# A change to a kernel

A Trainium2 kernel in raw Bass. Each change is traced through the code before it is run; then its result is given, and at the end why.

## The inputs

The reference program's inputs, by name, type and shape:

~~~text
x: float32 [16, 128, 128]
ctx_1024: float32 [16, 128, 128]
fside_BxSx4_0: float32 [16, 128, 4]
mask_Bx1x1xS2_ik0: int32 [16, 1, 1, 128]
g_xattn: float32 [2]
g_ffn: float32 [2]
L0_xattn_Wq: float32 [1024, 128]
L0_xattn_bq: float32 [1024]
L0_xattn_Wk: float32 [1024, 128]
L0_xattn_bk: float32 [1024]
L0_xattn_Wv: float32 [1024, 128]
L0_xattn_bv: float32 [1024]
L0_xattn_Wo: float32 [128, 1024]
L0_xattn_bo: float32 [128]
L0_xattn_Wg: float32 [16, 8]
L0_xattn_bg: float32 [16]
L0_ffn_router_prob: float32 [4, 256, 4]
L0_ffn_norm_w: float32 [128]
L0_ffn_norm_b: float32 [128]
L0_ffn_q_w: float32 [128, 128]
L0_ffn_q_b: float32 [128]
L0_ffn_k_w: float32 [128, 128]
L0_ffn_k_b: float32 [128]
L0_ffn_v_w: float32 [128, 128]
L0_ffn_v_b: float32 [128]
L0_ffn_o_w: float32 [128, 128]
L0_ffn_o_b: float32 [128]
L1_xattn_Wq: float32 [128, 128]
L1_xattn_bq: float32 [128]
L1_xattn_Wk: float32 [128, 128]
L1_xattn_bk: float32 [128]
L1_xattn_Wv: float32 [128, 128]
L1_xattn_bv: float32 [128]
L1_xattn_Wo: float32 [128, 128]
L1_xattn_bo: float32 [128]
L1_xattn_rel_emb: float32 [257, 16]
L1_ffn_router_w: float32 [8, 128]
L1_ffn_router_b: float32 [8]
L1_ffn_W: float32 [8, 128, 256]
L1_ffn_V: float32 [8, 128, 256]
L1_ffn_W_out: float32 [8, 256, 128]
~~~

## The kernel

This version passes the check below. Parts that the changes do not touch are left out, as marked.

~~~python
import math
from contextlib import ExitStack
import numpy as np
import concourse.bass as bass
from concourse import mybir
F32 = mybir.dt.float32
I32 = mybir.dt.int32
U32 = mybir.dt.uint32
ALU = mybir.AluOpType
ACT = mybir.ActivationFunctionType
AX = mybir.AxisListType
B, S, D = 16, 128, 128
NH, DK = 16, 64
PAIRS = NH * DK // 128
NF, NPF = 8, 16
NC = S // NPF
EPS = 1e-5
GMIN = 1e-6
NEG = -1e30
TWO_PI = 2.0 * math.pi
PI_HI = 6.28125
PI_LO = TWO_PI - PI_HI
ROUND = 1.5 * 2.0 ** 23
PI_SAFE = 3.1415925
NE, HID, CAP = 8, 256, 256
SLOTS = NE * CAP
ROW = D + 3
LAST = B - 1
EARLY = 4
def wait(eng, sem, value):
    if isinstance(value, int) and value <= 0:
        return
    eng.wait_ge(sem, value)
def over_batches(eng, body, tail=1, head=1):
    for b in range(2 * head):
        body(b, b % 2, b, b // 2)
    with eng.Fori(head, B // 2 - tail) as it:
        body(it * 2, 0, None, it)
        body(it * 2 + 1, 1, None, it)
    for b in range(B - 2 * tail, B):
        body(b, b % 2, b, b // 2)
# ... lines 42 to 86 left out
    def at(self, g, par):
        return g if self.NS == 4 else 2 * par + g
    def job_of_v(self, n):
        if isinstance(n, int) and n == 0:
            return 2
        if isinstance(n, int) and n == LAST:
            return LAST * 2 + 1
        return n * 2 + (2 if self.nested else 1)
    def job_of_h(self, n):
        return n if isinstance(n, int) and n < 2 else n * 2 + (-1 if self.nested else 0)
def build_program(nc, A, out, stop=99):
    ctx = ExitStack()
    with ctx:
        def sb(name, shape, dt=F32):
            return ctx.enter_context(nc.sbuf_tensor(name, shape, dt))
        def sem(name):
            return ctx.enter_context(nc.semaphore(name))
        banks = {n: ctx.enter_context(nc.psum_tensor(n, [128, 512], F32))
# ... lines 105 to 110 left out
        X = sb("X", [128, B, D])
# ... lines 112 to 119 left out
        KR = sb("KR", [128, 2, NC * S])
# ... lines 121 to 131 left out
        G = [sb(f"G{i}", [128, NH, S]) for i in range(2)]
# ... lines 133 to 152 left out
        PT = [sb(f"PT{i}", [128, 4, 128]) for i in range(2)]
# ... lines 154 to 175 left out
        NEST, REL = Stage(sem, "nest", 2, 16, True), Stage(sem, "rel", 4, 8, False)
        Eflat = pad[:]
        F, R, E = ([Eflat[:, 1024 * (2 * j + i):1024 * (2 * j + i) + 1024].rearrange("p (c m) -> p c m", c=NC)
                    for i in range(2)] for j in range(3))
        Kb = KR[:, 0, :].rearrange("p (c m) -> p c m", c=NC)
        def unit(i, shape):
            v = Eflat[:, 2048 * i:2048 * i + shape[0] * shape[1]]
            return v.rearrange("p (a m) -> p a m", a=shape[0])
# ... lines 184 to 191 left out
        BM = [unit(2 + i, [NH, 128]) for i in range(2)]
# ... lines 193 to 208 left out
        xg = nc.dram_tensor("slot_rows", (SLOTS, ROW), F32).ap()
# ... lines 210 to 212 left out
        def tile(i):
            return KR[:, i // 8, 128 * (i % 8):128 * (i % 8) + 128]
# ... lines 215 to 251 left out
        GD = 16 * 8
        block = ctx.enter_context(nc.Block())
        def vjob(b, i):
            return 2 + i if isinstance(b, int) and b < 0 else b * 5 + (6 + i)
        def xrow(n):
            return X[:, bass.ds(n, 1), :].rearrange("p a d -> p (a d)")
        def after(st, b, g, par, it):
            return (b, g + 1, par, it) if g < st.NS - 1 else (b + 1, 0, 1 - par, it + par)
        def small_pool(pool, st):
            def std(n, par, s_mv, s_var, s_rstd, mvt, r):
                pool.wait_ge(s_mv, n + 1)
                nc.gpsimd.tensor_tensor(r[:, par:par + 1], mvt[:, par, 1:2], epst[:], ALU.add).then_inc(s_var, 1)
                pool.wait_ge(s_var, n + 1)
                nc.gpsimd.tensor_tensor(r[:, par:par + 1], r[:, par:par + 1], mhalf[:], ALU.pow).then_inc(s_rstd, 1)
            def residual(n, par):
                pool.wait_ge(st.s_tx, n + 1)
                nc.gpsimd.tensor_tensor(tmpx, tmpx, gob, ALU.add).then_inc(st.s_res, 1)
                pool.wait_ge(st.s_res, n * 2 + 1)
                nc.gpsimd.tensor_tensor(xrow(n), xrow(n), tmpx, ALU.add).then_inc(st.s_res, 1)
            def norm_bias(n, par):
                pool.wait_ge(st.s_Ve, st.job_of_h(n) + 1)
                nc.gpsimd.tensor_tensor(hTs[par][:], hTs[par][:], nbT[:], ALU.add).then_inc(st.s_hb, 1)
            def keys(n, par):
                pool.wait_ge(st.s_qke, n + 1)
                if st.nested and isinstance(n, int) and n < 2:
                    pool.wait_ge(s_gd[n], B * GD)
                wait(pool, st.s_S, (n - 1) * st.NS)
                heads = st.K // st.dh
                nc.gpsimd.tensor_tensor(st.KZ[par], k2[par].unsqueeze(1).to_broadcast([128, heads, 128]),
                                        st.hm[:].unsqueeze(2).to_broadcast([128, heads, 128]), ALU.mult).then_inc(st.s_kz, 1)
            def bias(n, par):
                wait(pool, st.s_add, (n - 1) * st.NS)
                nc.gpsimd.tensor_tensor(BM[par], bias1, mneg[:, bass.ds(n, 1), :].to_broadcast([128, NH, 128]),
                                        ALU.add).then_inc(st.s_bm, 1)
# ... lines 286 to 339 left out
            def evict_qk(n, par):
                act.wait_ge(st.s_qk, n + 1)
                scale = D ** -0.5 if st.nested else st.dh ** -0.5
                nc.scalar.activation(q2[par], bA[:, 0:128], ACT.Identity, bias=st.bq[:], scale=scale)
                if not isinstance(n, int) or n >= 2:
                    act.wait_ge(st.s_kz, n - 1)
                nc.scalar.activation(k2[par], bA[:, 128:256], ACT.Identity, bias=st.bk[:]).then_inc(st.s_qke, 1)
            def evict_t(b, g):
                while g < 0:
                    g += st.NS
                    b = b - 1
                u = b * st.NS + g
                act.wait_ge(st.s_T, u + 1)
                wait(act, st.s_Of, u - 1)
                nc.scalar.copy(PT[g % 2][:].rearrange("p j q -> p (j q)"), bP2[g % 2][:, :]).then_inc(st.s_Te, 1)
            def gated(n, par):
                act.wait_ge(st.s_h1, n + 1)
                wait(act, st.s_res, n * 2)
                nc.scalar.activation(tmpx, h1[par], ACT.Identity, scale=gates[:, 1:2]).then_inc(st.s_tx, 1)
            def start(step):
                if st.nested and step == 3:
                    act.wait_ge(st.s_cst, 1)
                    gated(0, 0)
                elif st.nested and step == 4:
                    gated(1, 1)
                elif st.nested and step == 6:
                    gated(2, 0)
                elif step == 7:
                    act.wait_ge(st.s_cst, 1)
                    evict_qk(0, 0)
# ... lines 370 to 393 left out
            def run(follow=None):
                if st.nested:
                    evict_qk(1, 1)
                over_batches(act, body, 2, 1 if st.nested else 3)
                if follow is not None:
                    follow(7)
                evict_t(B, -1)
            return start, run
        def small_dve(dve, st, link, follow=None):
            V_ = nc.vector
            NS = st.NS
# ... lines 405 to 427 left out
            def stats(n, par, src, six, out2, s_st, s_mv):
                V_.bn_stats(six[:, par, :], src).then_inc(s_st, 1)
                dve.wait_ge(s_st, n + 1)
                V_.memset(spare[:, par:par + 1], 0.0)
                V_.bn_aggr(out2[:, par, :], six[:, par, :]).then_inc(s_mv, 1)
            def stats1(n, par):
                stats(n, par, xrow(n), st6, mv, st.s_st, st.s_mv)
            def norm1(n, par, dst, s_done):
                dve.wait_ge(st.s_rstd, n + 1)
                V_.tensor_scalar(dst, xrow(n), mv[:, par, 0:1], rstd[:, par:par + 1], ALU.subtract,
                                 ALU.mult).then_inc(s_done, 1)
            def inner_stats(n, par):
                if not isinstance(n, int) or n >= 2:
                    dve.wait_ge(st.s_tx, n - 1)
                norm1(n, par, h1[par], st.s_h1)
                dve.wait_ge(st.s_h1, n + 1)
                stats(n, par, h1[par], st62, mv2, st.s_st2, st.s_mv2)
            def inner_norm(n, par):
                dve.wait_ge(st.s_rstd2, n + 1)
                if not isinstance(n, int) or n >= 2:
                    dve.wait_ge(st.s_V, st.job_of_h(n - 2) + 1)
                V_.tensor_scalar(hS[par][:], h1[par], mv2[:, par, 0:1], rstd2[:, par:par + 1], ALU.subtract,
                                 ALU.mult).then_inc(st.s_h, 1)
            def evict_h(n, par, job):
                dve.wait_ge(st.s_V, job + 1)
                if not st.nested:
                    V_.tensor_copy(hTs[par][:], bV[:, 0:128]).then_inc(st.s_Ve, 1)
                    return
                V_.tensor_tensor(hTs[par][:], bV[:, 0:128], nwT[:], ALU.mult).then_inc(st.s_Ve, 1)
            def evict_v(par, job):
                dve.wait_ge(st.s_V, job + 1)
                V_.tensor_tensor(V2[par], bV[:, 0:128], st.bv[:], ALU.add).then_inc(st.s_Ve, 1)
            def evict_o(b, g, par):
                while g < 0:
                    g += NS
                    b = b - 1
                    par = 1 - par
                at = st.at(g, par)
                dve.wait_ge(st.s_Of, b * NS + (g + 1))
                dve.wait_ge(st.s_rs, b * NS + (g + 1))
                w = 4 * st.dh
                V_.tensor_tensor(O2[:, w * g:w * g + w].rearrange("p (j d) -> p j d", j=4),
                                 bO[:, 0:w].rearrange("p (j d) -> p j d", j=4),
                                 rs[:, at, :].unsqueeze(2).to_broadcast([128, 4, st.dh]), ALU.mult).then_inc(st.s_Oe, 1)
            def evict_ot(n):
                dve.wait_ge(st.s_ot, n + 1)
                V_.tensor_copy(OT2, bY1[:, 0:128]).then_inc(st.s_ote, 1)
# ... lines 475 to 666 left out
        def small_pe(pe, st, before, follow=None):
            NS = st.NS
            def mm(o, l, r, start=True, stop=True):
                return nc.tensor.matmul(o, l, r, start=start, stop=stop)
            def job_h(n, par, job):
                pe.wait_ge(st.s_h, n + 1)
                wait(pe, st.s_Ve, job)
                nc.tensor.transpose(bV[:, 0:128], hS[par][:], ident[:]).then_inc(st.s_V, 1)
            def source(par):
                return hTs[par] if st.nested else ctxS[par]
            def job_v(n, par, job):
                wait(pe, st.s_Ve, job)
                mm(bV[:, 0:128], source(par)[:], st.W[2][:]).then_inc(st.s_V, 1)
            def job_qk(n, par, hjob, half):
                if st.nested:
                    pe.wait_ge(st.s_hb, n + 1)
                else:
                    pe.wait_ge(st.s_Ve, hjob + 1)
                if not st.nested:
                    pe.wait_ge(st.s_ctx[par], (half + 1) * 16)
                wait(pe, st.s_qke, n)
                mm(bA[:, 0:128], st.W[0][:], hTs[par][:])
                mm(bA[:, 128:256], st.W[1][:], source(par)[:]).then_inc(st.s_qk, 1)
            def job_s(b, g, par):
                u = b * NS + g
                if g == 0:
                    pe.wait_ge(st.s_kz, b + 1)
                wait(pe, st.s_exp if st.nested else st.s_add, u - 1)
                block, at = divmod(g, st.K // (4 * st.dh))
                rows = slice(st.K * block, st.K * block + st.K)
                mm(bS[g % 2][:, :], q2[par][rows, :],
                   st.KZ[par][rows, 4 * at:4 * at + 4, :].rearrange("p h k -> p (h k)")).then_inc(st.s_S, 1)
            def job_t(b, g, par):
                while g < 0:
                    g += NS
                    b = b - 1
                    par = 1 - par
                u = b * NS + g
                pe.wait_ge(st.s_exp, u + 1)
                wait(pe, st.s_Te, u - 1)
                for j in range(4):
                    last = nc.tensor.transpose(bP2[g % 2][:, 128 * j:128 * j + 128], P4[st.at(g, par)][:, j, :], ident[:])
                last.then_inc(st.s_T, 1)
# ... lines 710 to 722 left out
            def job_ot(n):
                pe.wait_ge(st.s_Oe, n * NS + NS)
                wait(pe, st.s_ye, n)
                nc.tensor.transpose(bY1[:, 0:128], O2, ident[:]).then_inc(st.s_ot, 1)
            def job_y(n):
                pe.wait_ge(st.s_ote, n + 1)
                mm(bY1[:, 0:128], OT2, st.W[3][:]).then_inc(st.s_y, 1)
# ... lines 730 to 839 left out
        def route_steps(par, known, it):
            def due(since, m):
                return m if stop >= 4 and par == since % 2 and (known is None or known >= since) else None
            return due(3, it - 1), due(4, it - 2), due(5, it - 2), due(6, it - 3)
        def rows(m):
            return bass.ds(m * 2, 2)
        def route_stats(dve, m, j):
            nc.vector.bn_stats(st_r[:, j, :], xrow(m * 2 + j)).then_inc(m_st, 1)
            dve.wait_ge(m_st, m * 2 + (j + 1))
            nc.vector.memset(spare_r[:, j:j + 1], 0.0)
            nc.vector.bn_aggr(mv_r[:, j, :], st_r[:, j, :]).then_inc(m_mv, 1)
        def route_norm(dve, m):
            dve.wait_ge(m_rstd, m + 1)
            wait(dve, m_row, m)
            for j in range(2):
                nc.vector.tensor_scalar(hN[:, j, :], xrow(m * 2 + j), mv_r[:, j, 0:1], rstd_r[:, j:j + 1], ALU.subtract,
                                        ALU.mult).then_inc(m_h, 1)
        def route_evict(dve, m):
            dve.wait_ge(m_T, m + 1)
            nc.vector.tensor_copy(hR.rearrange("p n d -> p (n d)"), bA[:, 0:256]).then_inc(m_Te, 1)
        def route_scores(dve, m):
            dve.wait_ge(m_L, m + 1)
            nc.vector.tensor_tensor(scores, bA[:, 0:16].rearrange("p (n e) -> p n e", n=2),
                                    rb.unsqueeze(1).to_broadcast([128, 2, NE]), ALU.add).then_inc(m_Le, 1)
        def route_choose(dve, m):
            V_ = nc.vector
            def then(ins, i):
                ins.then_inc(m_ce, 1)
                dve.wait_ge(m_ce, m * 4 + (i + 1))
# ... lines 869 to 881 left out
        def route_count(dve, m):
            V_ = nc.vector
            def then(ins, i):
                ins.then_inc(m_co, 1)
                dve.wait_ge(m_co, m * 6 + (i + 1))
            dve.wait_ge(m_pre, m + 1)
            then(V_.tensor_tensor(pos, bV[:, 0:16].rearrange("p (n e) -> p n e", n=2),
                                  base.unsqueeze(1).to_broadcast([128, 2, NE]), ALU.add), 0)
            V_.tensor_tensor(base, base, bV[:, 16:24], ALU.add).then_inc(m_pos, 1)
        def route_slots(dve, m):
            V_ = nc.vector
            def then(ins, i):
                ins.then_inc(m_co, 1)
                dve.wait_ge(m_co, m * 6 + (i + 1))
            then(V_.tensor_tensor(picked, chosen, pos.unsqueeze(2).to_broadcast([128, 2, 2, NE]), ALU.mult), 1)
            then(V_.tensor_reduce(place, picked, AX.X, ALU.add), 2)
            then(V_.tensor_scalar(full, place, float(CAP), None, ALU.is_ge), 3)
            then(V_.scalar_tensor_tensor(slot, eid, float(CAP), place, ALU.mult, ALU.add), 4)
            then(V_.scalar_tensor_tensor(slot, full, float(16 * SLOTS), slot, ALU.mult, ALU.add), 5)
            V_.tensor_copy(slot_u[:, rows(m), :], slot).then_inc(m_slot, 1)
        def route_std(pool, m):
            pool.wait_ge(m_mv, m * 2 + 2)
            nc.gpsimd.tensor_tensor(rstd_r, mv_r[:, :, 1], epst[:].to_broadcast([128, 2]), ALU.add).then_inc(m_var, 1)
            pool.wait_ge(m_var, m + 1)
            nc.gpsimd.tensor_tensor(rstd_r, rstd_r, mhalf[:].to_broadcast([128, 2]), ALU.pow).then_inc(m_rstd, 1)
        def route_scatter(pool, m):
            pool.wait_ge(m_slot, m + 1)
            pool.wait_ge(m_row, m + 1)
            if m == 0:
                pool.wait_ge(m_fill, 16)
            for n in (2 * m, 2 * m + 1):
                for k in range(2):
                    nc.gpsimd.indirect_dma_start(
                        out=xg, out_offset=bass.IndirectOffsetOnAxis(ap=slot_u[:, n, k:k + 1], axis=0),
                        in_=Rows[:, n, :], in_offset=None, bounds_check=SLOTS - 1, oob_is_err=False).then_inc(m_put, 16)
        def route_row(act, m):
            act.wait_ge(m_h, m * 2 + 2)
            nc.scalar.copy(Rows[:, rows(m), 0:D], hN).then_inc(m_row, 1)
        def route_transpose(pe, m, qk):
            pe.wait_ge(m_h, m * 2 + 2)
            pe.wait_ge(REL.s_qke, qk)
            wait(pe, m_Le, m)
            nc.tensor.transpose(bA[:, 0:128], hN[:, 0, :], ident[:])
            nc.tensor.transpose(bA[:, 128:256], hN[:, 1, :], ident[:]).then_inc(m_T, 1)
        def route_logits(pe, m):
            pe.wait_ge(m_Te, m + 1)
            nc.tensor.matmul(bA[:, 0:8], hR[:, 0, :], rwT, start=True, stop=True)
            nc.tensor.matmul(bA[:, 8:16], hR[:, 1, :], rwT, start=True, stop=True).then_inc(m_L, 1)
        def route_prefix(pe, m, jobs):
            pe.wait_ge(m_cnt, m + 1)
            pe.wait_ge(REL.s_Ve, jobs)
            def mm(at, l, j, start=True, stop=True):
                return nc.tensor.matmul(bV[:, 8 * at:8 * at + 8], l, cnt[:, j, :], start=start, stop=stop)
            mm(0, ustrict, 0)
            mm(1, ustrict, 1, stop=False)
            mm(1, ones, 0, start=False)
            mm(2, ones, 0, stop=False)
            mm(2, ones, 1, start=False).then_inc(m_pre, 1)
        def experts_sp(sp):
            sp.wait_ge(REL.s_x, B)
            sp.dma_start(out.rearrange("b t d -> t b d"), X[:]).then_inc(s_out, 16)
            sp.wait_ge(m_put, 2 * B * 16)
            for e in range(NE):
                sp.dma_start(Xs[:, 2 * e:2 * e + 2, :],
                             xg[CAP * e:CAP * e + CAP, :].rearrange("(t p) d -> p t d", p=128)).then_inc(m_xs[e], 16)
# ... lines 947 to 962 left out
        def experts_act(act):
            route_row(act, 6)
            route_row(act, 7)
            for e in range(NE):
                act.wait_ge(m_xs[e], 16)
            nc.scalar.activation(behind, Xs[:, :, D], ACT.Exp).then_inc(m_exp, 1)
            for e in range(NE):
                act.wait_ge(m_ab, 2 * e + 1)
                wait(act, m_hid, e - 1)
                nc.scalar.activation(sil[e % 2], bAB[e % 2][1][:, :], ACT.Silu).then_inc(m_sil, 1)
                evict_result(act, e)
        def evict_result(act, e):
            act.wait_ge(m_y, e + 1)
            wait(act, m_add, 32 * (e - 1))
            if e == 0:
                act.wait_ge(m_ws, 1)
            for t in range(2):
                last = nc.scalar.activation(Ys[e % 2][:, 128 * t:128 * t + 128], bY[e % 2][:, 128 * t:128 * t + 128],
                                            ACT.Identity, scale=w_slot[:, 2 * e + t:2 * e + t + 1])
            last.then_inc(m_ye, 1)
        def experts_dve(dve, link):
            V_ = nc.vector
# ... lines 985 to 995 left out
            def slot_weights():
                dve.wait_ge(m_exp, 1)
                link(V_.tensor_scalar(w0, behind, 1.0, None, ALU.add))
                link(V_.reciprocal(w0, w0))
                link(V_.tensor_scalar(w0, w0, gates[:, 3:4], None, ALU.mult))
                link(V_.tensor_tensor(w1, w0, behind, ALU.mult))
                link(V_.tensor_tensor(first, Xs[:, :, D + 1], owner, ALU.is_equal))
                link(V_.tensor_tensor(w_slot, w0, w1, ALU.subtract))
                link(V_.tensor_tensor(w_slot, w_slot, first, ALU.mult))
                V_.tensor_tensor(w_slot, w_slot, w1, ALU.add).then_inc(m_ws, 1)
# ... lines 1006 to 1018 left out
            def mm(o, l, r, start=True, stop=True):
                return nc.tensor.matmul(o, l, r, start=start, stop=stop)
# ... lines 1021 to 1026 left out
            def result(e):
                pe.wait_ge(m_hid, e + 1)
                wait(pe, m_ye, e - 1)
                for t in range(2):
                    for c in range(2):
                        last = mm(bY[e % 2][:, 128 * t:128 * t + 128], hid[e % 2][:, 256 * c + 128 * t:256 * c + 128 * t + 128],
                                  Wout[:, e, c, :], start=c == 0, stop=c == 1)
                last.then_inc(m_y, 1)
            def transposes(e):
                pe.wait_ge(m_xs[e], 16)
                wait(pe, m_xTe, e - 1)
                for t in range(2):
                    last = nc.tensor.transpose(bXT[e % 2][:, 128 * t:128 * t + 128], Xs[:, 2 * e + t, 0:D], ident[:])
                last.then_inc(m_xT, 1)
# ... lines 1041 to 1049 left out
                    last.then_inc(m_ab, 1)
                result(e)
        @block.sync
        def _(sp):
            sp.dma_start(ident[:], A["ident"]).then_inc(s_ld, 16)
            sp.dma_start(graw[:], A["gates"].partition_broadcast(128)).then_inc(s_ld, 16)
            sp.dma_start(pn[:], A["box_pn"]).then_inc(s_ldb, 16)
            sp.dma_start(phase[:], A["phase"]).then_inc(s_ldb, 16)
            for part, s_part in ((slice(0, EARLY), s_ldb), (slice(EARLY, B), s_ldr)):
                sp.dma_start(valM[:, part, :], A["box_row"][0][:, part, :]).then_inc(s_part, 16)
                sp.dma_start(rowM[:, part, :], A["box_row"][1][:, part, :]).then_inc(s_part, 16)
            sp.dma_start(X[:], A["x"].rearrange("b t d -> t b d")).then_inc(s_ldx, 16)
            for dst, name in ((wrep, "wg"), (delta, "delta"), (bgp, "bg"), (WqT, "WqT"), (WkT, "WkT"), (WvT, "WvT"),
                              (WoT, "WoT"), (bq, "bq"), (bk, "bk")):
                sp.dma_start(dst[:], A[name]).then_inc(s_ldw, 16)
            sp.dma_start(bvb[:], A["bv"].partition_broadcast(128)).then_inc(s_ldw, 16)
            sp.dma_start(bob[:], A["bo"].partition_broadcast(128)).then_inc(s_ldw, 16)
            for st in (NEST, REL):
                n = st.name
                for dst, name in zip(st.W + [st.bq, st.bk, st.hm], ("Wq", "Wk", "Wv", "Wo", "bq", "bk", "hm")):
                    sp.dma_start(dst[:], A[f"{name}_{n}"]).then_inc(st.s_w, 16)
                for dst, name in ((st.bv, "bv"), (st.bo, "bo")):
                    sp.dma_start(dst[:], A[f"{name}_{n}"].partition_broadcast(128)).then_inc(st.s_w, 16)
            sp.dma_start(nwb[:], A["norm_wb"]).then_inc(NEST.s_w, 16)
            sp.dma_start(wideT[:], A["wideT"]).then_inc(NEST.s_w, 16)
            sp.dma_start(wide[:], A["wide"]).then_inc(NEST.s_w, 16)
            def load_ctx(n, par, known):
                if known is None or known >= 2:
                    wait(sp, s_V, vjob(n - 3, 3) + 1)
                sp.dma_start(ctxS[par][:], A["ctxT"][:, bass.ds(n, 1) if not isinstance(n, int) else slice(n, n + 1), :]
                             .rearrange("d a t -> d (a t)")).then_inc(s_ctx[par], 16)
            def spread(b1, par, known):
                for hg in range(2):
                    wait(sp, s_Ge, b1 * 4 + (2 * hg + 2))
                    wait(sp, s_P, (b1 - 1) * 4)
                    for h in range(8):
                        sp.dma_start(G[par][:, 8 * hg + h, :],
                                     Gc[hg][NPF * h:NPF * h + NPF, :, :].rearrange("n c m -> n (c m)")).then_inc(s_gd[hg], 16)
            load_ctx(0, 0, 0)
            load_ctx(1, 1, 1)
            def body(b, par, known, it):
                spread(b, par, known)
                if known is None or known + 2 <= LAST:
                    load_ctx(b + 2, par, None if known is None else known + 2)
            over_batches(sp, body)
            sp.wait_ge(s_x1, B)
            sp.wait_ge(s_G, 4 * B)
            sp.dma_start(bias1, A["rel_bias"]).then_inc(REL.s_w, 16)
            sp.dma_start(mrow.bitcast(I32), A["mask"].partition_broadcast(128)).then_inc(REL.s_w, 16)
            if stop >= 4:
                for dst, name in ((We, "W_e"), (Ve, "V_e"), (Wout, "W_out"), (rwT, "rwT"), (ustrict, "ustrict")):
                    sp.dma_start(dst[:] if dst in (We, Ve, Wout) else dst, A[name]).then_inc(m_w, 16)
                sp.dma_start(token.bitcast(I32), A["token"]).then_inc(m_w, 16)
                sp.dma_start(owner, A["owner"].partition_broadcast(128)).then_inc(m_w, 16)
                sp.dma_start(blank[:].bitcast(I32), A["blank"].partition_broadcast(128)).then_inc(m_w, 16)
                for dst, name in ((rb, "rb"), (iota8, "iota8")):
                    sp.dma_start(dst, A[name].partition_broadcast(128)).then_inc(m_w, 16)
                sp.wait_ge(m_w, 16 * 10)
                sp.dma_start(xg.rearrange("(a p) r -> p a r", p=128),
                             blank[:].unsqueeze(1).to_broadcast([128, SLOTS // 128, ROW])).then_inc(m_fill, 16)
            def rel_ctx(n, par, known):
                if known is None or known >= 2:
                    wait(sp, REL.s_V, REL.job_of_v(n - 2) + 1)
                else:
                    sp.wait_ge(s_x1, B)
                sp.dma_start(ctxS[par][:], A["ctxT"][:, bass.ds(n, 1) if not isinstance(n, int) else slice(n, n + 1), :]
                             .rearrange("d a t -> d (a t)")).then_inc(REL.s_ctx[par], 16)
            if stop >= 3:
                rel_ctx(0, 0, 0)
                rel_ctx(1, 1, 1)
                def body(b, par, known, it):
                    if known is None or known + 2 <= LAST:
                        rel_ctx(b + 2, par, None if known is None else known + 2)
                over_batches(sp, body)
            if stop < 4:
                sp.wait_ge([None, s_x1, NEST.s_x, REL.s_x][stop], B)
                sp.dma_start(out.rearrange("b t d -> t b d"), X[:]).then_inc(s_out, 16)
                sp.wait_ge(s_out, 16)
            else:
                experts_sp(sp)
        @block.gpsimd
        def _(pool):
            pool.wait_ge(s_ldb, 64)
            pool.wait_ge(s_lnw, 1)
            pool.wait_ge(s_const, 1)
            def relations(n, par):
                if isinstance(n, int) and n in (2, 3, 4):
                    pool.wait_ge(s_early, n - 1)
                nc.gpsimd.tensor_tensor(F[par], valM[:, bass.ds(n, 1), :].to_broadcast([128, NC, S]),
                                        valN[:, bass.ds(n, 1), :].rearrange("p a c -> p (a c)").unsqueeze(2)
                                        .to_broadcast([128, NC, S]), ALU.subtract).then_inc(s_sub, 1)
                pool.wait_ge(s_sub, n + 1)
                nc.gpsimd.tensor_tensor(F[par], F[par], scl[:, bass.ds(n, 1), :].rearrange("p a c -> p (a c)").unsqueeze(2)
                                        .to_broadcast([128, NC, S]), ALU.mult).then_inc(s_scl, 1)
            def turns(n, par):
                def const(i):
                    return factor[:, i:i + 1].unsqueeze(1).to_broadcast([128, NC, S])
                pool.wait_ge(s_ln, n + 1)
                pool.wait_ge(s_sin, n - 1)
                nc.gpsimd.tensor_tensor(R[par], F[par], const(0), ALU.mult).then_inc(s_turn, 1)
                pool.wait_ge(s_turn, (n - 3) * 5 + 1)
                if isinstance(n, int) and n == 3:
                    pool.wait_ge(s_early, 4)
                else:
                    pool.wait_ge(s_redc, (n - 3) * 2)
                nc.gpsimd.tensor_tensor(Kb, R[par], const(1), ALU.mult).then_inc(s_turn, 1)
                pool.wait_ge(s_turn, (n - 3) * 5 + 2)
                nc.gpsimd.tensor_tensor(Kb, Kb, phase[:, 0:1].unsqueeze(1).to_broadcast([128, NC, S]),
                                        ALU.add).then_inc(s_turn, 1)
                pool.wait_ge(s_turn, (n - 3) * 5 + 3)
                nc.gpsimd.tensor_tensor(Kb, Kb, const(2), ALU.add).then_inc(s_turn, 1)
                pool.wait_ge(s_turn, (n - 3) * 5 + 4)
                nc.gpsimd.tensor_tensor(Kb, Kb, const(2), ALU.subtract).then_inc(s_turn, 1)
            def prep(n, par):
                pool.wait_ge(s_mv, n + 1)
                nc.gpsimd.tensor_tensor(rstd[:, par:par + 1], mv[:, par, 1:2], epst[:], ALU.add).then_inc(s_var, 1)
                pool.wait_ge(s_var, n + 1)
                nc.gpsimd.tensor_tensor(rstd[:, par:par + 1], rstd[:, par:par + 1], mhalf[:], ALU.pow).then_inc(s_rstd, 1)
            for n in range(2):
                relations(n, n)
            for n in range(2):
                prep(n, n)
            for n in range(2, 5):
                if n == EARLY:
                    pool.wait_ge(s_lnw, 2)
                relations(n, n % 2)
                if n == 2:
                    prep(n, 0)
            def body(b, par, known, it):
                if known is None or known + 3 <= LAST:
                    turns(b + 3, 1 - par)
                if known is None or known + 5 <= LAST:
                    relations(b + 5, 1 - par)
                if known is None or known + 3 <= LAST:
                    prep(b + 3, 1 - par)
            over_batches(pool, body, 3)
            if stop >= 2:
                small_pool(pool, NEST)
            if stop >= 3:
                small_pool(pool, REL)
            if stop >= 4:
                experts_pool(pool)
        @block.scalar
        def _(act):
            act.wait_ge(s_ld, 32)
            nc.scalar.activation(gates[:], graw[:], ACT.Tanh).then_inc(s_xb, 1)
            def size_logs(part):
                nc.scalar.activation(valM[64:128, part, :], valM[64:128, part, :], ACT.Ln, bias=one[64:128]).then_inc(s_lnw, 1)
            act.wait_ge(s_row, 1)
            nc.scalar.activation(valN[64:128], valN[64:128], ACT.Ln, bias=one[64:128])
            size_logs(slice(0, EARLY))
            act.wait_ge(s_row, 2)
            size_logs(slice(EARLY, B))
            def logs(n, par):
                act.wait_ge(s_abs, n + 1)
                nc.scalar.activation(F[par][0:64], F[par][0:64], ACT.Ln).then_inc(s_ln, 1)
            def sines(n, par):
                act.wait_ge(s_red, n + 1)
                wait(act, s_G, (n - 1) * 4)
                nc.scalar.activation(E[par], R[par], ACT.Sin, bias=phase[:, 1:2]).then_inc(s_sin, 1)
            def evict_qk(b1, par, g):
                act.wait_ge(s_qk, b1 * 4 + (g + 1))
                for i in range(2):
                    t = 2 * g + i
                    last = nc.scalar.activation(qS[par][:, t, :], bA[:, 128 * i:128 * i + 128], ACT.Identity,
                                                bias=bq[:, t:t + 1], scale=DK ** -0.5)
                last.then_inc(s_qke, 1)
            def evict_g(b1, g):
                hg, half = g // 2, g % 2
                act.wait_ge(s_G, b1 * 4 + (g + 1))
                if not isinstance(b1, int) or b1 > 0:
                    wait(act, s_gd[hg], b1 * GD)
                nc.scalar.activation(Gc[hg][:, 4 * half:4 * half + 4, :].rearrange("p c m -> p (c m)"), bG[:, :],
                                     ACT.Identity, bias=bgp[:, hg:hg + 1]).then_inc(s_Ge, 1)
            logs(0, 0)
            logs(1, 1)
            sines(0, 0)
            act.wait_ge(s_wb, 1)
            for g in range(4):
                evict_g(0, g)
                evict_qk(0, 0, g)
                if g == 1:
                    sines(1, 1)
                    logs(2, 0)
                elif g == 2:
                    logs(3, 1)
            def body(b, par, known, it):
                for g in range(4):
                    u = b * 4 + g
                    act.wait_ge(s_mx, u + 1)
                    wait(act, s_T, u - 1)
                    for j in range(4):
                        last = nc.scalar.activation(Pe[g % 2][:, j, :], bS[g % 2][:, 128 * j:128 * j + 128], ACT.Exp,
                                                    bias=nmx[:, g % 2, j:j + 1])
                    last.then_inc(s_exp, 1)
                    if known != 0 or g > 0:
                        act.wait_ge(s_T, u)
                        wait(act, s_Of, u - 2)
                        nc.scalar.copy(PT[(g - 1) % 2][:].rearrange("p j q -> p (j q)"),
                                       bP[:, :]).then_inc(s_Te, 1)
                    if g == 1 and (known is None or known + 2 <= LAST):
                        sines(b + 2, par)
                    if known is None or known < LAST:
                        evict_g(b + 1, g)
                        evict_qk(b + 1, 1 - par, g)
                    if g == 3 and (known is None or known + 4 <= LAST):
                        logs(b + 4, par)
                    if known is not None and known >= B - 2:
                        start_nest(4 * (known - (B - 2)) + g)
            start_nest, run_nest = small_act(act, NEST)
            start_rel, run_rel = small_act(act, REL)
            over_batches(act, body, 3)
            act.wait_ge(s_T, 4 * B)
            nc.scalar.copy(PT[1][:].rearrange("p j q -> p (j q)"), bP[:, :]).then_inc(s_Te, 1)
            if stop >= 2:
                run_nest(start_rel)
            if stop >= 3:
                run_rel()
            if stop >= 4:
                experts_act(act)
        @block.vector
        def _(dve):
            chain = [0]
            def link(ins):
                chain[0] += 1
                ins.then_inc(s_c, 1)
                dve.wait_ge(s_c, chain[0])
            V_ = nc.vector
            V_.memset(mhalf[:], -0.5)
            V_.memset(epst[:], EPS)
            V_.memset(one[:], 1.0)
            for i, v in enumerate((100.0, 1.0 / TWO_PI, ROUND)):
                V_.memset(factor[:, i:i + 1], v)
            dve.wait_ge(s_ldb, 64)
            def box_rows(part):
                V_.tensor_tensor(valM[64:128, part, :], rowM[64:128, part, :], valM[64:128, part, :], ALU.subtract)
                V_.tensor_tensor(valM[0:64, part, :], rowM[0:64, part, :], valM[0:64, part, :], ALU.add).then_inc(s_row, 1)
            V_.tensor_tensor(valN[64:128], pn[64:128, 1], pn[64:128, 0], ALU.subtract)
            V_.tensor_tensor(valN[0:64], pn[0:64, 0], pn[0:64, 1], ALU.add)
            box_rows(slice(0, EARLY))
            link(V_.tensor_tensor(scl[0:64], pn[0:64, 1], pn[0:64, 0], ALU.subtract))
            link(V_.tensor_scalar(scl[0:64], scl[0:64], 1.0, None, ALU.add))
            link(V_.reciprocal(scl[0:64], scl[0:64]))
            V_.memset(scl[64:128], -1.0)
            V_.tensor_scalar(scl[0:64], scl[0:64], 0.5, None, ALU.mult).then_inc(s_const, 1)
            dve.wait_ge(s_ldr, 32)
            box_rows(slice(EARLY, B))
            def magnitude(n, par):
                dve.wait_ge(s_scl, n + 1)
                Fu = F[par][0:64].bitcast(U32)
                V_.tensor_scalar(Fu, Fu, 0x7FFFFFFF, None, ALU.bitwise_and).then_inc(s_absb, 1)
            def bound(n, par):
                dve.wait_ge(s_absb, n + 1)
                V_.tensor_scalar(F[par][0:64], F[par][0:64], 1e-3, None, ALU.max).then_inc(s_abs, 1)
            def turns_off(n, par, part):
                if part == 0:
                    dve.wait_ge(s_turn, (n - 3) * 5 + 5)
                else:
                    dve.wait_ge(s_redc, (n - 3) * 2 + 1)
                V_.scalar_tensor_tensor(R[par], Kb, -(PI_HI, PI_LO)[part], R[par], ALU.mult, ALU.add).then_inc(s_redc, 1)
            def clamp(n, par):
                if isinstance(n, int) and n < 3:
                    dve.wait_ge(s_early, n + 1)
                else:
                    dve.wait_ge(s_redc, (n - 3) * 2 + 2)
                V_.tensor_scalar(R[par], R[par], phase[:, 2:3], phase[:, 3:4], ALU.max, ALU.min).then_inc(s_red, 1)
            def angles(n, par):
                dve.wait_ge(s_ln, n + 1)
                if n == 2:
                    dve.wait_ge(s_sin, 1)
                link(V_.tensor_scalar(R[par], F[par], 100.0, None, ALU.mult))
                V_.tensor_scalar(Kb, R[par], 1.0 / TWO_PI, phase[:, 0:1], ALU.mult, ALU.add).then_inc(s_early, 1)
                dve.wait_ge(s_early, n + 1)
                link(V_.tensor_scalar(Kb, Kb, ROUND, -ROUND, ALU.add, ALU.add))
                link(V_.scalar_tensor_tensor(R[par], Kb, -PI_HI, R[par], ALU.mult, ALU.add))
                if n < 2:
                    link(V_.scalar_tensor_tensor(R[par], Kb, -PI_LO, R[par], ALU.mult, ALU.add))
                    clamp(n, par)
                else:
                    link(V_.scalar_tensor_tensor(R[par], Kb, -PI_LO, R[par], ALU.mult, ALU.add))
                    V_.memset(spare[:, 1:2], 0.0).then_inc(s_early, 1)
            for n in range(2):
                magnitude(n, n)
                bound(n, n)
            angles(0, 0)
            dve.wait_ge(s_ldw, 16 * 11)
            for hg in range(2):
                last = V_.tensor_tensor(Wblk[:, hg], wrep[:, 8 * hg:8 * hg + 8].unsqueeze(2).to_broadcast([128, 8, NPF]),
                                        delta[:].unsqueeze(1).to_broadcast([128, 8, NPF]), ALU.mult)
            link(last)
            link(V_.tensor_scalar(bq[:], bq[:], DK ** -0.5, None, ALU.mult))
            dve.wait_ge(s_xb, 1)
            link(V_.tensor_scalar(bob[:], bob[:], gates[:, 0:1], None, ALU.mult))
            dve.wait_ge(s_ldx, 16)
            V_.memset(sums[:], 0.0).then_inc(s_wb, 1)
            def prep(n, par):
                xb = X[:, bass.ds(n, 1), :].rearrange("p a d -> p (a d)")
                V_.bn_stats(st6[:, par, :], xb).then_inc(s_st, 1)
                dve.wait_ge(s_st, n + 1)
                V_.memset(spare[:, par:par + 1], 0.0)
                V_.bn_aggr(mv[:, par, :], st6[:, par, :]).then_inc(s_mv, 1)
            def norm(n, par):
                xb = X[:, bass.ds(n, 1), :].rearrange("p a d -> p (a d)")
                dve.wait_ge(s_rstd, n + 1)
                wait(dve, s_mv, n + 1)
                V_.tensor_scalar(hS[par][:], xb, mv[:, par, 0:1], rstd[:, par:par + 1], ALU.subtract,
                                 ALU.mult).then_inc(s_h, 1)
            def evict_h(par, job):
                dve.wait_ge(s_V, job + 1)
                V_.tensor_copy(hTs[par][:], bV[:, 0:128]).then_inc(s_Ve, 1)
            def evict_v(par, g, job):
                dve.wait_ge(s_V, job + 1)
                V_.tensor_tensor(Vs[par][:, 256 * g:256 * g + 256], bV[:, 0:256], bvb[:, 256 * g:256 * g + 256],
                                 ALU.add).then_inc(s_Ve, 1)
            def evict_k(b1, par, g):
                dve.wait_ge(s_qke, b1 * 4 + (g + 1))
                V_.tensor_tensor(kS[par][:, 2 * g:2 * g + 2, :], bA[:, 256:512].rearrange("p (i k) -> p i k", i=2),
                                 bk[:, 2 * g:2 * g + 2].unsqueeze(2).to_broadcast([128, 2, 128]), ALU.add).then_inc(s_ke, 1)
            def evict_o(b, g):
                while g < 0:
                    g += 4
                    b = b - 1
                dve.wait_ge(s_Of, b * 4 + (g + 1))
                dve.wait_ge(s_rs, b * 4 + (g + 1))
                V_.tensor_tensor(Os[:, 4 * g:4 * g + 4, :], bO[:, 0:256].rearrange("p (j d) -> p j d", j=4),
                                 rs[:, g, :].unsqueeze(2).to_broadcast([128, 4, DK]), ALU.mult).then_inc(s_Oe, 1)
            def evict_ot(n, half):
                dve.wait_ge(s_ot, n * 2 + (half + 1))
                V_.tensor_copy(OTs[:, 4 * half:4 * half + 4, :].rearrange("p t q -> p (t q)"), bY1[:, :]).then_inc(s_ote, 1)
            def evict_y(n):
                dve.wait_ge(s_y, n + 1)
                V_.scalar_tensor_tensor(xrow(n), bY1[:, 0:128], gates[:, 0:1], xrow(n), ALU.mult, ALU.add).then_inc(s_ye, 1)
                dve.wait_ge(s_ye, n + 1)
                V_.tensor_tensor(xrow(n), xrow(n), bob[:], ALU.add).then_inc(s_x1, 1)
            for n in range(3):
                prep(n, n % 2)
                if n < 2:
                    norm(n, n)
            evict_h(0, 0)
            evict_h(1, 1)
            angles(1, 1)
            for g in range(4):
                evict_k(0, 0, g)
                evict_v(0, g, vjob(-1, g))
                if g in (1, 2):
                    magnitude(g + 1, (g + 1) % 2)
                    bound(g + 1, (g + 1) % 2)
            angles(2, 0)
            def top(b, g):
                u = b * 4 + g
                dve.wait_ge(s_S, u + 1)
                wait(dve, s_exp, u - 1)
                V_.tensor_reduce(nmx[:, g % 2, :], bS[g % 2][:, :].rearrange("p (j k) -> p j k", j=4), AX.X,
                                 ALU.max, negate=True).then_inc(s_mx, 1)
            top(0, 0)
            def body(b, par, known, it):
                for g in range(4):
                    u = b * 4 + g
                    first = known == 0
                    more = known is None or known < LAST
                    if g == 3 and not first:
                        evict_ot(b - 1, 0)
                    if more or g < 3:
                        top(b + (g + 1) // 4, (g + 1) % 4)
                    if not (first and g == 0):
                        dve.wait_ge(s_P, u)
                        V_.reciprocal(rs[:, (g - 1) % 4, :], sums[:, (g - 1) % 4, :]).then_inc(s_rs, 1)
                    if not (first and g < 3):
                        evict_o(b, g - 3)
                    if g == 1 and (known is None or known + 3 <= LAST):
                        prep(b + 3, 1 - par)
                    if g == 0 and (known is None or known + 2 <= LAST):
                        norm(b + 2, par)
                    dve.wait_ge(s_exp, u + 1)
                    if g % 2 == 0:
                        dve.wait_ge(s_gd[g // 2], (b + 1) * GD)
                    for j in range(4):
                        last = V_.scalar_tensor_tensor(Pe[g % 2][:, j, :], G[par][:, 4 * g + j, :], GMIN,
                                                       Pe[g % 2][:, j, :], ALU.max, ALU.mult,
                                                       accum_out=sums[:, g, j:j + 1])
                    last.then_inc(s_P, 1)
                    if g == 3 and not first:
                        evict_ot(b - 1, 1)
                    if g == 1 and known not in (0, 1):
                        evict_y(b - 2)
                    if more:
                        evict_v(1 - par, g, vjob(b, g))
                        evict_k(b + 1, 1 - par, g)
                    two, three, four = (known is None or known + n <= LAST for n in (2, 3, 4))
                    if g == 0 and two:
                        clamp(b + 2, par)
                    if g == 0 and four:
                        magnitude(b + 4, par)
                    if g == 1 and four:
                        bound(b + 4, par)
                    if g in (2, 3) and three:
                        turns_off(b + 3, 1 - par, g - 2)
                    if known is not None and known >= B - 2:
                        start_nest(4 * (known - (B - 2)) + g)
                if known is None or known + 2 <= LAST:
                    evict_h(par, vjob(b, 4))
# ... lines 1451 to 1473 left out
        def _(pe):
            M = nc.tensor.matmul
            def mm(o, l, r, start=True, stop=True):
                return M(o, l, r, start=start, stop=stop)
            def job_h(n, par, job):
                pe.wait_ge(s_h, n + 1)
                wait(pe, s_Ve, job)
                nc.tensor.transpose(bV[:, 0:128], hS[par][:], ident[:]).then_inc(s_V, 1)
            def job_v(n, par, g, job, half):
                if g == 0:
                    pe.wait_ge(s_ctx[par], (half + 1) * 16)
                wait(pe, s_Ve, job)
                mm(bV[:, 0:256], ctxS[par][:], WvT[:, 256 * g:256 * g + 256]).then_inc(s_V, 1)
            def job_qk(n, par, g, hjob, half):
                if g == 0:
                    pe.wait_ge(s_Ve, hjob + 1)
                    pe.wait_ge(s_ctx[par], (half + 1) * 16)
                wait(pe, s_ke, n * 4 + g)
                for i in range(2):
                    t = 2 * g + i
                    mm(bA[:, 128 * i:128 * i + 128], WqT[:, 128 * t:128 * t + 128], hTs[par][:])
                for i in range(2):
                    t = 2 * g + i
                    last = mm(bA[:, 256 + 128 * i:384 + 128 * i], WkT[:, 128 * t:128 * t + 128], ctxS[par][:])
                last.then_inc(s_qk, 1)
            def job_g(n, par, g):
                if g == 0:
                    pe.wait_ge(s_sin, n + 1)
                wait(pe, s_Ge, n * 4 + g)
                hg, half = g // 2, g % 2
                mm(bG[:, :], Wblk[:, hg].rearrange("p h n -> p (h n)"),
                   E[par][:, 4 * half:4 * half + 4, :].rearrange("p c m -> p (c m)")).then_inc(s_G, 1)
            def job_t(b, g):
                while g < 0:
                    g += 4
                    b = b - 1
                u = b * 4 + g
                pe.wait_ge(s_P, u + 1)
                wait(pe, s_Te, u)
                for j in range(4):
                    last = nc.tensor.transpose(bP[:, 128 * j:128 * j + 128], Pe[g % 2][:, j, :], ident[:])
                last.then_inc(s_T, 1)
# ... lines 1516 to 1528 left out
            def job_ot(n, half):
                pe.wait_ge(s_Oe, n * 4 + (2 * half + 2))
                if half == 0:
                    wait(pe, s_ye, n)
                else:
                    pe.wait_ge(s_ote, n * 2 + 1)
                for i in range(4):
                    t = 4 * half + i
                    last = nc.tensor.transpose(bY1[:, 128 * i:128 * i + 128],
                                               Os[:, 2 * t:2 * t + 2, :].rearrange("p h d -> p (h d)"), ident[:])
                last.then_inc(s_ot, 1)
            def job_y(n):
                pe.wait_ge(s_ote, n * 2 + 2)
                for t in range(PAIRS):
                    last = mm(bY1[:, 0:128], OTs[:, t, :], WoT[:, t, :], start=t == 0, stop=t == PAIRS - 1)
                last.then_inc(s_y, 1)
            def job_s(b, g, par):
                u = b * 4 + g
                first, half = 4 * (g // 2), g % 2
                if half == 0:
                    pe.wait_ge(s_ke, b * 4 + (2 * (g // 2) + 2))
                wait(pe, s_exp, u - 1)
                rows = slice(64 * half, 64 * half + 64)
                for i in range(4):
                    last = mm(bS[g % 2][:, 128 * i:128 * i + 128], qS[par][rows, first + i, :], kS[par][rows, first + i, :])
                last.then_inc(s_S, 1)
# ... lines 1555 to 1611 left out
NAMES = ["x", "ctxT", "ident", "gates", "box_pn", "box_row", "phase", "wg", "delta", "bg", "WqT", "WkT", "WvT",
# ... lines 1613 to 1615 left out
def layouts(I):
    a = {k: np.asarray(v) for k, v in I.items()}
    f32 = np.float32
    L = {}
# ... lines 1620 to 1631 left out
    L["delta"] = np.tile(np.eye(NPF, dtype=f32), (NF, 1))
# ... lines 1633 to 1645 left out
    for n, w, src in (("nest", 16, "L0_ffn_{}_{}"), ("rel", 8, "L1_xattn_{}{}")):
# ... lines 1647 to 1651 left out
        L[f"hm_{n}"] = np.tile(np.repeat(np.eye(rows // w, dtype=f32), w, axis=0), (128 // rows, 1))
# ... lines 1653 to 1673 left out
def kernel(**inputs):
    import concourse.bacc as bacc
    from concourse.bass_utils import run_bass_kernel_spmd
    L = layouts(inputs)
    nc = bacc.Bacc("TRN2", target_bir_lowering=False, num_devices=1)
    A = {n: nc.dram_tensor(n + "_dram", L[n].shape, mybir.dt.from_np(L[n].dtype), kind="ExternalInput").ap()
         for n in NAMES}
    out = nc.dram_tensor("out_dram", (B, S, D), F32, kind="ExternalOutput").ap()
    build_program(nc, A, out)
    r = run_bass_kernel_spmd(nc, [{n + "_dram": L[n] for n in NAMES}], core_ids=[0])
    return r.results[0]["out_dram"]
~~~

## The check

Each version is built for the chip and then run in the instruction-level simulator with its race detector on. The run must end, and the outputs must be finite and agree with the reference within bounds. A version can fail by a data race, a semaphore race, a deadlock, NaN or inf, wrong values, a read of memory that it has not written, or a refusal by the build. The simulator fills memory that was never written with NaN and refuses most reads of bytes that still belong to an earlier tile.

## Change 1, to the kernel above

~~~diff
--- before.py
+++ after.py
@@ -1247,7 +1247,7 @@
                         wait(act, s_Of, u - 2)
                         nc.scalar.copy(PT[(g - 1) % 2][:].rearrange("p j q -> p (j q)"),
                                        bP[:, :]).then_inc(s_Te, 1)
-                    if g == 1 and (known is None or known + 2 <= LAST):
+                    if g == 3 and (known is None or known + 2 <= LAST):
                         sines(b + 2, par)
                     if known is None or known < LAST:
                         evict_g(b + 1, g)
~~~

### Trace

1. The diff has one hunk, in the ScalarE `body` of the first stage: `if g == 1 and (...)` becomes `if g == 3 and (...)` around `sines(b + 2, par)`. It touches the position of one activation, which reads `R[par]` and writes `E[par]`, its waits on `s_red` and `s_G`, and its increment of `s_sin`. No shape, bank or count changes. The prologue calls `sines(0, 0)` and `sines(1, 1)` stay.

2. Count and parity. Body b issues `sines(b + 2, par)` once, for b = 0..13, under the same guard. Body 0 gives n = 2, E[0], `s_sin` 3. Body 7 gives n = 9, E[1], `s_sin` 10. Body 13 gives n = 15, E[1], `s_sin` 16. `over_batches(act, body, 3)` unrolls 0, 1 and 10..15 and loops over 2..9, and the guard is true throughout the loop. Totals are unchanged.

3. Can the waits inside `sines` be met at the later place? `act.wait_ge(s_red, n + 1)` in body 0 asks for 3. VectorE issues `clamp(b + 2, par)` at g == 0 of its body b, before it needs anything from g = 3. `wait(act, s_G, (n - 1) * 4)` asks for 4 in body 0, while `evict_g(1, 0)`, earlier on the same queue, has already waited for 5. Both waits are easier than before.

4. Does TensorE need the sine earlier? `job_g(n, par, 0)` waits `pe.wait_ge(s_sin, n + 1)` and `wait(pe, s_Ge, n * 4 + g)`. For n = b + 2 the second asks for (b+2)*4, which comes from `evict_g(b + 1, 3)`. That call stands after the moved `sines(b + 2, par)` in the same g = 3 pass. For n = 2, `s_Ge` = 8 follows `s_sin` = 3 in ScalarE order. So wherever the omitted TensorE body places `job_g`, its existing wait was already met only later than the new sine position; no cycle is added here.

5. Does `evict_g(b + 1, 3)` itself depend on this sine? It waits for `s_G` = (b+1)*4+4, produced by `job_g(b + 1, ..., 3)`, which uses E of batch b+1. That was written by `sines(b + 1)` in body b-1, or in the prologue for b = 0. The moved sine is not required.

6. Other users of `s_sin`. Pool `turns(n)` has `pool.wait_ge(s_ln, n + 1)` and `pool.wait_ge(s_sin, n - 1)`. For n = b + 3 the latter means `sines(b + 1)`, now at g = 3 of body b-1. `s_ln` for `logs(b + 3)` comes from `logs(b + 4)` of body b-1, also at g == 3 and below the sine. For n = 4: `s_sin` 3 and `s_ln` 5, both from ScalarE body 0, sine first. The log wait already dominated. VectorE `angles(2, 0)` waits for `s_sin` 1, from the prologue.

7. Might R be overwritten before the delayed read? The next writer of R[par] after batch b+2 is `turns(b + 4)`, whose `s_sin` wait asks for b + 3, exactly this sine. `turns_off(b + 4)` waits for `s_turn` after those Pool writes. During body b, `turns(b + 3)` and `turns_off(b + 3, 1 - par, ...)` touch the other R buffer. For batch 15, no `turns(17)` exists, so the next stage must be examined.

8. Might E be overwritten or read wrongly? E[par] was last read by `job_g(b, ...)`, covered by `s_G` >= (b+1)*4. Its next write, `sines(b + 4)`, waits for `s_G` = (b+3)*4. Readers of batch b+2 wait for `s_sin` b+3.

9. The stage change: `pad` is reused, `BM` being `unit(2 + i)`, whose first unit is columns 4096..6143, exactly E[0] and E[1]. The last sine moved from body 13 g = 1 to body 13 g = 3. VectorE and ScalarE call `start_nest` only from body 14. ScalarE is strict FIFO by the Trainium skill's PSUM page. VectorE in body 13 waits in `evict_k(14, ..., 3)` for `s_qke`, incremented after the moved sine. Pool's printed `keys` waits for the stage's `s_qke` and, in the nested stage's calls for n < 2, for `s_gd[n]` at B*GD, both far later. `BM` belongs to the additive-bias path, and `bias1` is loaded only after `sp.wait_ge(s_G, 4 * B)`. The omitted part of `small_pool` cannot be judged from here.

10. Neighbours on ScalarE: `sines` now precedes `evict_g`, `evict_qk` and `logs(b + 4)` at g = 3. These touch Gc, qS and F, disjoint from R and E. The activation and operands are unchanged, so legality is unchanged; table switches affect time only.

11. Weighing: no printed wait becomes circular, and each reuse of R and E keeps an explicit semaphore. The riskiest access is the delayed read of R[par], closed by `pool.wait_ge(s_sin, n - 1)`; the possible stall of TensorE is closed by `wait(pe, s_Ge, n * 4 + g)`. The forecast is a pass.

Verdict before the run: it passes the check (chance of passing: 95 in 100).

### Result

The version passed the check.

## Why change 1 passed

A near version deadlocked:

~~~text
DeadlockException: Deadlock detected!
simulate(): machine quiescent with 45 timeline(s) still parked — deadlock:
  core 0 I-1157: parked on SemWait { wait: SyncWait { sync_type: semaphore, id: 117, ant_name: Some("s_red"), wait_mode: sem_ge_imm, wait_value: Some(3), wait_reg: None }, receive_overhead_ns: 4 }
  core 0 I-116: parked on SemWait { wait: SyncWait { sync_type: semaphore, id: 138, ant_name: Some("s_Ge"), wait_mode: sem_ge_imm, wait_value: Some(6), wait_reg: None }, receive_overhead_ns: 0 }
[cut]
~~~

From that version to this one:

~~~diff
--- before.py
+++ after.py
@@ -1248,5 +1248,5 @@
                         nc.scalar.copy(PT[(g - 1) % 2][:].rearrange("p j q -> p (j q)"),
                                        bP[:, :]).then_inc(s_Te, 1)
-                    if g == 0 and (known is None or known + 2 <= LAST):
+                    if g == 3 and (known is None or known + 2 <= LAST):
                         sines(b + 2, par)
                     if known is None or known < LAST:
~~~

The easiest place to break is the wait inside the moved call: `sines(b + 2, par)` waits for `s_red` >= b + 3. VectorE gives that increment in `clamp(b + 2, par)` at its g = 0, but only after `evict_k(b + 1, 1 - par, g)`, which waits for `s_qke`. In body 0 that is `b1 * 4 + (g + 1)` = 5, and ScalarE supplies the fifth increment in `evict_qk(1, 1, 0)`.

In the near version `sines(2, 0)` stands ahead of that `evict_qk` in the g = 0 pass. ScalarE waits for `s_red` 3, VectorE for `s_qke` 5, and neither moves. The message prints I-1157 parked on `s_red` 3. I-116, parked on `s_Ge` 6, is likely a knock-on: `evict_g(1, 0)` also stands behind the sine, so the count stays at the prologue's 4. The message does not print the `s_qke` wait; that link comes from the code.

Here `if g == 3` puts the sine after the `evict_qk(b + 1, 1 - par, g)` calls of g = 0, 1 and 2, so `clamp` can be reached. The later sine starves nobody in the printed code: `job_g` for batch b + 2 waits for `s_Ge` (b + 2) * 4, met only after it, and `turns(b + 4)` waits for `s_sin` b + 3 before overwriting R.

On a chip. No chip run of this version is shown, and a pass in the simulator leaves that open.

The trace in hindsight. Steps 4, 6 and 7 decided it: they show that the delayed sine holds back no printed wait and that R keeps its guard. Step 3 reached the right end but is thin: it placed `clamp` at VectorE's g == 0 without tracing `evict_k(1, 1, 0)` before it and its `s_qke` 5, the link that deadlocked the near version. Step 7 left the last R buffers to the next stage, and step 9 left part of `small_pool` open; the pass settles both for this simulator run only. The omitted TensorE body was not needed for step 4, since the `s_Ge` wait inside `job_g` is printed.

To carry over. When a call containing a wait moves within an in-order engine's loop body, trace what the signalling engine waits for before its increment, and check that the moving engine issues those signals ahead of the call; then check who waits on the moved call's own increment.
